# A change to a kernel

A Trainium2 kernel in raw Bass. Each change is traced through the code before it is run; then its result is given, and at the end why.

## The inputs

The reference program's inputs, by name, type and shape:

~~~text
x: float32 [1250, 1024]
src: int32 [21250]
dst: int32 [21250]
edge_weight: float32 [21250]
L0_gnn_bias: float32 [1024]
L0_ffn_enc_W: float32 [1024, 256]
L0_ffn_enc_b: float32 [256]
L0_ffn_s2c_W: float32 [256, 64]
L0_ffn_s2c_b: float32 [64]
L0_ffn_rW1: float32 [64, 64]
L0_ffn_rb1: float32 [64]
L0_ffn_rW2: float32 [64, 8]
L0_ffn_rb2: float32 [8]
L0_ffn_We1: float32 [8, 64, 128]
L0_ffn_be1: float32 [8, 128]
L0_ffn_We2: float32 [8, 128, 64]
L0_ffn_be2: float32 [8, 64]
L0_ffn_c2s_W: float32 [64, 256]
L0_ffn_c2s_b: float32 [256]
L0_ffn_dec_W: float32 [256, 1024]
L0_ffn_dec_b: float32 [1024]
L0_ffn_ln_g: float32 [1024]
L0_ffn_ln_b: float32 [1024]
L1_gnn_W: float32 [1024, 1024]
L1_gnn_b: float32 [1024]
L1_ffn_w_gate: float32 [384, 1024]
L1_ffn_w_up: float32 [384, 1024]
L1_ffn_w_down: float32 [1024, 384]
~~~

## The kernel

This version passes the check below. Parts that the changes do not touch are left out, as marked.

~~~python
from contextlib import ExitStack
import concourse.bass as bass
import numpy as np
from concourse import mybir
F32 = mybir.dt.float32
F32R = mybir.dt.float32r
BF16 = mybir.dt.bfloat16
F16 = mybir.dt.float16
I16 = mybir.dt.int16
U32 = mybir.dt.uint32
I32 = mybir.dt.int32
ALU = mybir.AluOpType
ACT = mybir.ActivationFunctionType
AX = mybir.AxisListType
RMAX = bass.bass_isa.ReduceOp.max
N = 1250
D = 1024
E = 21250
P = 125
TILES = N // P
PAIRS = TILES // 2
# ... lines 22 to 27 left out
KD = D // 128
# ... lines 29 to 33 left out
QI = 384
QC = QI // 128
PAIR = 2 * P
EPS = 1e-5
RAW = 2
LAYER0 = ("gnn_bias", "ffn_enc_W", "ffn_enc_b", "ffn_s2c_W", "ffn_s2c_b", "ffn_rW1", "ffn_rb1", "ffn_rW2",
          "ffn_rb2", "ffn_We1", "ffn_be1", "ffn_We2", "ffn_be2", "ffn_c2s_W", "ffn_c2s_b", "ffn_dec_W",
# ... lines 41 to 46 stand in the diff
        self.eng, self.sem, self.base, self.n = eng, sem, base, 0
    def __call__(self, ins):
        self.step(ins)
        self.wait()
    def step(self, ins):
# ... lines 52 to 55 left out
def sb(nc, ctx, name, shape, dt=F32):
    return ctx.enter_context(nc.sbuf_tensor(name, shape, dt))
def psum(nc, ctx, name, shape, dt=F32):
    return ctx.enter_context(nc.psum_tensor(name, shape, dt))
def sems(nc, ctx, *names):
    return [ctx.enter_context(nc.semaphore(n)) for n in names]
def build_matrices(nc, src, dst, weight, x, X, ident, WT, CT, deg, dinv, deg_dram):
    with ExitStack() as ctx:
# ... lines 64 to 67 left out
        coef = record[:, :, :].bitcast(BF16)[:, :, 4:8]
# ... lines 69 to 91 left out
        (edges_in, rows_ready, iota_ready, ident_ready, cols_turned, cols_ready, coef_ready, marks_ready,
         most_ready, table_ready, front_free, middle_free, back_free, front_ready, middle_ready, back_ready, block_built, block_copied, w_summed,
         turned, evacuated, loop_link, deg_out, deg_in, dinv_ready, x_in, diag_ready) = sems(
# ... lines 95 to 99 left out
        moved = [sems(nc, ctx, *(f"moved{par}{q}" for q in range(4))) for par in range(2)]
        dve_link, pool_link = sems(nc, ctx, "dve_link", "pool_link")
        weights_in = sems(nc, ctx, "weights_in")[0]
# ... lines 103 to 112 left out
        def _(sp):
# ... lines 114 to 119 left out
            def body(g, with_w, last):
                for par in range(2):
                    for q in range(4):
                        sp.wait_ge(block_copied, copied)
                        if q == 0:
                            sp.wait_ge(w_summed, summed)
                            sp.wait_ge(turned, read)
# ... lines 127 to 144 left out
        def _(pool):
# ... lines 146 to 158 left out
            with pool.Fori(0, WCH // 2) as g:
                for par in range(2):
# ... lines 161 to 165 left out
                    pool.tensor_tensor(out, parts[:, par, 0], parts[:, par, 1], ALU.add).then_inc(loop_link, 1)
                    pool.wait_ge(loop_link, c + 1)
                    hold(2 * par + 1)
                    pool.tensor_tensor(out, out, parts[:, par, 2], ALU.add).then_inc(w_summed, 1)
            pool.wait_ge(deg_in, 16)
            pool.tensor_scalar(deg[:, :], deg[:, :], 1.0, None, ALU.add).then_inc(pool_link, 1)
# ... lines 172 to 256 left out
        def _(pe):
# ... lines 258 to 301 left out
            def turn(g, par, per):
                for q in range(4):
                    pe.wait_ge(moved[par][q], per)
                for k in range(3):
# ... lines 306 to 309 left out
                    ins.then_inc(turned, 1)
# ... lines 311 to 322 left out
        def _(act):
            for t in range(TILES):
                act.dma_start(X[:, t], x[P * t:P * t + P, :]).then_inc(x_in, 16)
            def copy(g, k, last_pair=False):
# ... lines 327 to 332 left out
                act.activation(block_out[:, q], B[k % 2][:, 0:N], ACT.Copy,
                               accum_out=degrees[:, bass.ds(b, 1)]).then_inc(block_copied, 1)
            def evacuate(g, par):
                for k in range(3):
                    j, m = 4 * k, min(4, TILES - 4 * k)
                    act.wait_ge(turned, 6 * g + 3 * par + k + 7)
                    act.activation(CT[0:P, j:j + m, bass.ds(128 * (2 * g + par), 128)],
                                   TP[(k + par) % 2][0:P, 0:128 * m].rearrange("p (j d) -> p j d", j=m),
                                   ACT.Copy).then_inc(evacuated, 1)
# ... lines 342 to 352 left out
def wait_at(eng, sem, value):
    eng.wait_ge(sem, value)
    if not isinstance(value, int):
        eng.nop(nofuse=True)
class Steps:
    def __init__(self, eng, sem, base):
        self.eng, self.sem, self.base, self.n = eng, sem, base, 0
    def __call__(self, ins):
        ins.then_inc(self.sem, 1)
        self.n += 1
        wait_at(self.eng, self.sem, self.base + self.n)
def tile_of(X, i):
    return X[:, bass.ds(i, 1), :].rearrange("p a d -> p (a d)")
def layer0(nc, weights, X, ident, WT, scale4, shift4, deg, dinv, passes):
    (bias0, enc_W, enc_b, s2c_W, s2c_b, rW1, rb1, rW2, rb2, We1, be1, We2, be2, c2s_W, c2s_b,
     dec_W, dec_b, ln_g, ln_b) = weights
    with ExitStack() as ctx:
# ... lines 370 to 390 left out
        xT1 = sb(nc, ctx, "xT1", [128, KD, PAIR])
        xT2 = sb(nc, ctx, "xT2", [128, KD, PAIR])
# ... lines 393 to 415 left out
        mhalf = sb(nc, ctx, "mhalf2", [P, 2])
        deg_most = sb(nc, ctx, "deg_most", [P, TILES])
        most = sb(nc, ctx, "most_parts", [1, 1])
        nmean = sb(nc, ctx, "nmean", [P, 2])
        TR = [psum(nc, ctx, f"TR{i}", [128, 512]) for i in range(2)]
# ... lines 421 to 434 stand in the diff
        LAST = PAIRS - 1
        LOADS = 17
        def pairs(eng, prologue, body):
            prologue()
            with eng.Fori(0, LAST - 1) as p:
# ... lines 440 to 442 left out
        def is_first(p):
            return isinstance(p, int) and p == 0
        def fill(p, k):
            return 8 * p + 4 * (k - 1)
        block = ctx.enter_context(nc.Block())
        @block.sync
        def _(sp):
            loads = []
            def load(tile, ap, slow=False, sem=w_in):
# ... lines 452 to 455 left out
            load(bias0r[:, :], row(bias0, D), sem=rows_in)
            load(lnbr[:, :], row(ln_b, D), sem=rows_in)
# ... lines 458 to 471 left out
            load(decW[:, :, :], dec_W.rearrange("(k p) d -> p k d", p=128))
            load(decbr[:, :], row(dec_b, D))
            load(lngr[:, :], row(ln_g, D))
            assert len(loads) == LOADS + 2
            sp.wait_ge(rows_in, 32)
# ... lines 477 to 489 stand in the diff
                            ins = pe.transpose(TR[j % 2][:, at:at + P], xn[:, s, f:f + 128], ident[0:P, 0:P])
                    ins.then_inc(tr_ready, 1)
# ... lines 492 to 498 stand in the diff
                                    start=(k == 0), stop=(k == KD - 1))
                ins.then_inc(y_ready, 1)
            def use(p, u):
                wait_at(pe, f_done[u % 2], 6 * p + u // 2 + 1)
                return F[u % 2]
            def left_bank(p, u):
                wait_at(pe, f_done[u % 2], 6 * p + u // 2 + 2)
            def prologue():
                turn(0, 1)
                for part in range(4):
                    gnn(0, part)
            def body(p, n, m):
                turn(p, 2)
# ... lines 512 to 518 stand in the diff
                        ins = pe.matmul(f[:, PAIR * m:PAIR * m + PAIR], encW[:, k, 128 * m:128 * m + 128], xT2[:, k, :],
                                        start=(k == 0), stop=(k == KD - 1))
                ins.then_inc(f_ready, 1)
                if n is not None:
                    gnn(n, 0)
# ... lines 524 to 527 left out
                ins.then_inc(f_ready, 1)
# ... lines 529 to 532 left out
                pe.matmul(f[0:M1, 0:PAIR], rW1s[:, :], contT[:, :], start=True, stop=True).then_inc(f_ready, 1)
                for u in range(4):
# ... lines 535 to 538 left out
                    ins.then_inc(f_ready, 1)
# ... lines 540 to 544 left out
                ins.then_inc(f_ready, 1)
                left_bank(p, 5)
                left_bank(p, 6)
                for s in range(2):
# ... lines 549 to 552 left out
                    ins.then_inc(f_ready, 1)
                if n is not None:
                    gnn(n, 2)
                wait_at(pe, moe_ready, 2 * p + 2)
# ... lines 557 to 559 left out
                ins.then_inc(f_ready, 1)
# ... lines 561 to 567 left out
                ins.then_inc(f_ready, 1)
                left_bank(p, 11)
                for part in range(4):
                    s, half = part // 2, part % 2
                    wait_at(pe, dec_free, 4 * p + part + 1)
                    for k in range(2):
                        ins = pe.matmul(DP[half][0:P, :], spikT[:, k, P * s:P * s + P],
                                        decW[:, k, 512 * half:512 * half + 512], start=(k == 0), stop=(k == 1))
                    ins.then_inc(dec_ready, 1)
# ... lines 577 to 600 stand in the diff
                    ins = act.activation(flatT[:, m, :], f[:, PAIR * m:PAIR * m + PAIR], ACT.Sigmoid,
                                         bias=encb[:, m:m + 1])
                ins.then_inc(f_done[0], 1)
                f = computed(p, 1)
                act.activation(contT[:, :], f[0:M1, 0:PAIR], ACT.Identity, bias=s2cb[:, :]).then_inc(f_done[1], 1)
                f = computed(p, 2)
                act.activation(routT[:, :], f[0:M1, 0:PAIR], ACT.Tanh, bias=rb1s[:, :]).then_inc(f_done[0], 1)
                for u in range(4):
# ... lines 609 to 612 left out
                    ins.then_inc(f_done[(3 + u) % 2], 1)
                wait_at(act, lead_ready, p + 1)
                act.activation(share[:, :, :], lead[:, :, :], ACT.Sigmoid).then_inc(share_ready, 1)
# ... lines 616 to 619 left out
                ins.then_inc(f_done[1], 1)
                for part in range(4):
                    wait_at(act, dec_free, 4 * p + part + 3)
# ... lines 623 to 626 left out
        def _(pool):
            pool.memset(mhalf[:, :], -0.5).then_inc(consts, 1)
            pool.iota(iota8i[:, :], [[1, EX]], base=0, channel_multiplier=0).then_inc(consts, 1)
            pool.partition_all_reduce(deg_most[:, :], deg[:, :], P, RMAX).then_inc(deg_found, 1)
            pool.wait_ge(consts, 2)
# ... lines 632 to 648 left out
            def body(p, n, m):
# ... lines 650 to 654 left out
                pool.wait_ge(w_in, 16 * LOADS)
# ... lines 656 to 660 left out
                pool.tensor_scalar(nmean[:, :], mv[:, 3, :, 0], -1.0, None, ALU.mult).then_inc(pool_steps, 1)
# ... lines 662 to 669 left out
        def _(dve):
            dve.wait_ge(consts, 2)
            dve.tensor_copy(iota8[:, :], iota8i[:, :]).then_inc(consts, 1)
            dve.wait_ge(consts, 3)
            def norm(step, p, k, rows):
# ... lines 675 to 682 left out
                dve.tensor_scalar(veps[:, k], mv[:, k, :, 1], EPS, None, ALU.add).then_inc(var_ready[k], 1)
# ... lines 684 to 686 left out
            def normalise(step, p, k):
                xn = (xn1, xn2)[k - 1]
                norm(step, p, k, lambda s: tile_of(X, 2 * p + s))
                if not is_first(p):
                    wait_at(dve, tr_ready, fill(p, k) - 4)
# ... lines 692 to 695 left out
            def add_gnn(p, part):
                s, half = part // 2, part % 2
                wait_at(dve, y_ready, 4 * p + part + 1)
                if part == 0:
                    wait_at(dve, x_biased, p + 1)
                t = tile_of(X, 2 * p + s)[:, 512 * half:512 * half + 512]
                return dve.tensor_tensor(t, Y[half][0:P, :], t, ALU.add).then_inc(y_free, 1)
            def added(p):
                wait_at(dve, y_free, 4 * p + 4 + 2)
# ... lines 705 to 710 stand in the diff
                normalise(step, 1, 1)
                for part in range(4):
# ... lines 713 to 718 stand in the diff
                    add_gnn(n, 0)
                if m is not None:
                    normalise(step, m, 1)
                if n is not None:
                    add_gnn(n, 1)
                dve.wait_ge(w_in, 16 * LOADS)
                f = computed(p, 7)
                dve.tensor_tensor(logits[:, :, :], f[0:P, 0:2 * EX].rearrange("p (s e) -> p s e", s=2),
                                  rb2r[:, :].unsqueeze(1).broadcast_to([P, 2, EX]), ALU.add).then_inc(f_done[1], 1)
                wait_at(dve, f_done[1], 6 * p + 3 + 2)
# ... lines 729 to 735 left out
                dve.tensor_tensor(lead[:, :, 1], top8[:, :, 1], top8[:, :, 0], ALU.subtract).then_inc(lead_ready, 1)
                step(dve.tensor_copy(top_f[:, :, :], top_i[:, :, :]))
                wait_at(dve, share_ready, p + 1)
# ... lines 739 to 744 left out
                for s in range(2):
                    f = computed(p, 8 + s)
                    ins = dve.tensor_tensor(mixed[:, s], f[0:P, :], be2r[:, :], ALU.add).then_inc(f_done[s], 1)
                wait_at(dve, f_done[0], 6 * p + 4 + 2)
                wait_at(dve, f_done[1], 6 * p + 4 + 2)
# ... lines 750 to 753 left out
                for s in range(2):
                    dve.tensor_reduce(moe[:, s], mixed[:, s].rearrange("p (e m) -> p m e", e=EX), AX.X, ALU.add
                                      ).then_inc(moe_ready, 1)
# ... lines 757 to 759 left out
                dve.tensor_copy(moeT[:, :], f[0:M1, 0:PAIR]).then_inc(f_done[0], 1)
                if n is not None:
                    add_gnn(n, 3)
                    added(n)
                    normalise(step, n, 2)
                for part in range(4):
                    s, half = part // 2, part % 2
# ... lines 767 to 772 stand in the diff
                for s in range(2):
                    ins = apply(p, 3, s, dec[:, s, :], dec[:, s, :])
                ins.then_inc(normed, 1)
                wait_at(dve, gained, p + 1)
                wait_at(dve, x_shifted, p + 1)
# ... lines 778 to 791 left out
            dve.wait_ge(scaled, PAIRS)
def quant_view(CT):
    return CT[:, :, :].rearrange("p t d -> p (t d)").bitcast(F32)[:, 0:2 * QC * D].rearrange("p (m d) -> p m d", d=D)
class Dequantise:
    def __init__(self, nc, ctx, name, blocks):
        self.buf = sb(nc, ctx, name, [128, 3, blocks])
        self.shape = [128, blocks, 32]
        self.scales_ready, self.divided, self.rounded, self.ready = sems(
            nc, ctx, *(name + n for n in ("_scales", "_divided", "_rounded", "_ready")))
    def scales(self, dve, step, w, n):
        if not isinstance(n, int) or n > 0:
            wait_at(dve, self.ready, n)
        step(dve.tensor_reduce(self.buf[:, 0], w, AX.X, ALU.max, apply_absolute_value=True))
        step(dve.tensor_scalar(self.buf[:, 1], self.buf[:, 0], 1.0 / 7.0, 1e-12, ALU.mult, ALU.max))
        dve.reciprocal(self.buf[:, 2], self.buf[:, 1]).then_inc(self.scales_ready, 1)
# ... lines 807 to 810 left out
    def round(self, dve, step, w, n):
        wait_at(dve, self.divided, n + 1)
        step(dve.tensor_scalar(w, w, MAGIC, None, ALU.add))
        dve.tensor_scalar(w, w, -MAGIC, 7.0, ALU.add, ALU.min).then_inc(self.rounded, 1)
# ... lines 815 to 818 left out
def chunk_products(pe, out, high, low, counts, before=None):
# ... lines 820 to 822 left out
        for part in (high, low):
# ... lines 824 to 828 left out
def aggregate_rest(nc, X, CT, AG, CTf, high, low, A, value, scale4, shift4, passes):
    with ExitStack() as ctx:
        rest_steps, rest_staged, rest_done = sems(nc, ctx, "rest_steps", "rest_staged", "rest_done")
# ... lines 832 to 857 left out
        def _(pe):
            with if_needed(pe):
                with pe.Fori(0, KD) as f:
                    wait_at(pe, rest_staged, f + 1)
                    chunk_products(pe, A[0], high[:, 0], low[:, 0], CTf).then_inc(rest_done, 1)
def aggregate(nc, X, CT, w1raw, AG, scale4, shift4, passes, w_layer1, w_gate, w_up):
    with ExitStack() as ctx:
        CTf = sb(nc, ctx, "CTf", [P, TILES, N], F32R)
        high = sb(nc, ctx, "high", [P, 2, TILES, 128], F32R)
        low = sb(nc, ctx, "low", [P, 2, TILES, 128], F32R)
# ... lines 868 to 870 left out
        (w1_in, quant_in, counts_even, counts_odd, zeroed, staged_ready, agg_ready, agg_done, valued,
         high_ready, zero_steps) = sems(
            nc, ctx, "w1_in", "quant_in", "counts_even", "counts_odd", "zeroed4", "staged_ready", "agg_ready",
            "agg_done", "valued", "high_ready", "zero_steps")
        GU = quant_view(CT)
        block = ctx.enter_context(nc.Block())
        @block.sync
        def _(sp):
# ... lines 879 to 881 left out
            sp.dma_start(GU[:, 0:QC], w_gate.rearrange("(m p) d -> p m d", p=128)).then_inc(quant_in, 16)
            sp.dma_start(GU[:, QC:2 * QC], w_up.rearrange("(m p) d -> p m d", p=128)).then_inc(quant_in, 16)
# ... lines 884 to 896 left out
        def _(act):
            def value(f, par):
# ... lines 899 to 905 left out
                act.activation(high[:, par], values[:, par], ACT.Copy).then_inc(high_ready, 1)
# ... lines 907 to 910 left out
        def _(dve):
# ... lines 912 to 918 left out
            def add(f, par):
                wait_at(dve, agg_ready, f + 3)
                at = AG[:, bass.ds(f, 1), :].rearrange("p a n -> p (a n)")
                dve.tensor_tensor(at, A[par][:, 0:N], at, ALU.add).then_inc(agg_done, 1)
# ... lines 923 to 935 left out
            dve.wait_ge(agg_done, KD + 2)
        @block.tensor
        def _(pe):
            def products(f, par, before=None):
                wait_at(pe, staged_ready, f + 1 + 2)
                wait_at(pe, agg_done, f + 1)
                chunk_products(pe, A[par], high[:, par], low[:, par], CTf, before).then_inc(agg_ready, 1)
            def tile_ready(i):
                pe.wait_ge((counts_even, counts_odd)[i % 2], i // 2 + 1)
            for free in (agg_ready, agg_done, staged_ready):
                pe.sem_inc(free, 2)
# ... lines 947 to 951 left out
def layer1_gnn(nc, X, GU, w1raw, AG, dinv, scale5, shift5, largest, w_layer1, bias1):
    with ExitStack() as ctx:
        W1h = sb(nc, ctx, "W1h", [128, KD, D], F32R)
        W1l = sb(nc, ctx, "W1l", [128, KD, D], F32R)
        agh = sb(nc, ctx, "agh", [128, 2, KD, P], F32R)
        agl = sb(nc, ctx, "agl", [128, 2, KD, P], F32R)
# ... lines 958 to 965 left out
        Z = [psum(nc, ctx, f"Z{i}", [128, 512]) for i in range(4)]
        raw_in = sems(nc, ctx, *(f"raw_in{k}" for k in range(RAW)))
        (bias_in, w1_high, w1_split, ag_high, ag_split, z_ready, z_free, zeroed, var_ready, rstd_ready,
         pool_steps, first_steps, loop_steps, last_steps) = sems(
# ... lines 970 to 980 left out
        def _(sp):
            sp.dma_start(biasr[:, :], bias1.rearrange("(a n) -> a n", a=1).broadcast_to([P, D])).then_inc(bias_in, 16)
# ... lines 983 to 986 left out
            for buffer, sem in enumerate(raw_in):
                sp.wait_ge(sem, 16 * len(range(RAW + buffer, KD, RAW)))
            sp.wait_ge(bias_in, 16)
        @block.gpsimd
        def _(pool):
            pool.memset(mhalf[:, :], -0.5).then_inc(zeroed, 1)
            pool.memset(largest[:, :], 0.0).then_inc(zeroed, 1)
# ... lines 994 to 996 left out
            with pool.Fori(0, PAIRS) as g:
# ... lines 998 to 1000 left out
                pool.tensor_scalar(nmean[:, :], mv[:, :, 0], -1.0, None, ALU.mult).then_inc(pool_steps, 1)
                wait_at(pool, rstd_ready, g + 1)
                wait_at(pool, pool_steps, 2 * g + 1)
                pool.tensor_copy(scale5[:, bass.ds(2 * g, 2)], rstd[:, :])
                pool.tensor_tensor(shift5[:, bass.ds(2 * g, 2)], nmean[:, :], rstd[:, :], ALU.mult
                                   ).then_inc(pool_steps, 1)
                quant.multiply(pool, weights_of(g), g + 1)
        @block.tensor
        def _(pe):
# ... lines 1010 to 1017 stand in the diff
            for k in range(KD):
                pe.wait_ge(w1_split, k + 1)
                for part in range(4):
                    ins = products(part, k)
                    if k == KD - 1:
                        ins.then_inc(z_ready, 1)
            with pe.Fori(1, PAIRS) as g:
                for part in range(4):
                    wait_at(pe, ag_split, 2 * g + part // 2 + 1)
                    wait_at(pe, z_free, 4 * g + part + 1)
# ... lines 1028 to 1031 left out
        def _(act):
            def high(i, s):
                act.activation(agh[:, s], columns(i), ACT.Copy).then_inc(ag_high, 1)
            high(0, 0)
            high(1, 1)
            for k in range(KD):
                if k >= RAW:
                    act.wait_ge(raw_in[k % RAW], 16 * (k // RAW))
                act.activation(W1h[:, k], w1raw[:, k % RAW], ACT.Copy).then_inc(w1_high, 1)
# ... lines 1041 to 1045 left out
        def _(dve):
            def low(i, s):
                wait_at(dve, ag_high, i + 1)
                dve.tensor_tensor(agl[:, s], columns(i), agh[:, s].bitcast(F32), ALU.subtract).then_inc(ag_split, 1)
            def dense(g, s):
                for half in range(2):
                    part = 2 * s + half
                    wait_at(dve, z_ready, 4 * g + part + 1)
                    at = slice(512 * half, 512 * half + 512)
                    dve.scalar_tensor_tensor(z[:, s, at], Z[part][0:P, :], dinv[:, bass.ds(2 * g + s, 1)],
                                             biasr[:, at], ALU.mult, ALU.add).then_inc(z_free, 1)
            def body(step, g, more):
# ... lines 1058 to 1076 left out
                dve.tensor_scalar(veps[:, :], mv[:, :, 1], EPS, None, ALU.add).then_inc(var_ready, 1)
# ... lines 1078 to 1094 left out
            quant.scales(dve, step, weights_of(2 * QC - 1), 0)
            quant.round(dve, step, weights_of(2 * QC - 1), 0)
            dve.wait_ge(bias_in, 16)
            dve.wait_ge(zeroed, 2)
            with dve.Fori(0, LAST) as g:
                body(Steps(dve, loop_steps, X3_STEPS * g), g, True)
            body(Steps(dve, last_steps, 0), LAST, False)
# ... lines 1102 to 1114 stand in the diff
        sc = sb(nc, ctx, "sc", [128, 16])
        coef = sb(nc, ctx, "coef5", [P, 2, TILES])
        big2 = sb(nc, ctx, "big2", [128, 2, PAIRS])
        big3 = sb(nc, ctx, "big3", [128, 2, QC])
# ... lines 1119 to 1136 stand in the diff
        @block.gpsimd
        def _(pool):
            pool.memset(magic[:, :], MAGIC).then_inc(magic_set, 1)
            def reduce(n, a, k):
                pool.wait_ge(found, n + 1)
                pool.partition_all_reduce(red[:, a:a + k], big[:, a:a + k], 128, RMAX).then_inc(reduced, 1)
            reduce(0, 0, 1)
            quant.divide(pool, wd_blocks, 0)
            quant.multiply(pool, wd_blocks, 0)
            reduce(1, 1, 2)
            reduce(2, 3, 1)
            reduce(3, 4, 1)
# ... lines 1149 to 1161 stand in the diff
                lstep = Steps(dve, q_steps, 2 * g)
                for s in range(2):
                    ins = dve.tensor_scalar(q[:, s], tile_of(X, 2 * g + s), coef[:, 0, bass.ds(2 * g + s, 1)],
                                            coef[:, 1, bass.ds(2 * g + s, 1)], ALU.mult, ALU.add)
                lstep(ins)
                for s in range(2):
                    ins = dve.tensor_scalar(q[:, s], q[:, s], MAGIC, None, ALU.add)
                lstep(ins)
                dve.tensor_scalar(q[:, :, :].rearrange("p s d -> p (s d)"), q[:, :, :].rearrange("p s d -> p (s d)"),
                                  -MAGIC, 32767.0, ALU.add, ALU.min).then_inc(q_ready, 1)
            def measure(g):
                wait_at(dve, h_done, 3 * g + 6)
# ... lines 1174 to 1186 stand in the diff
            dve.wait_ge(measured, PAIRS)
            dve.tensor_reduce(big[:, 1:3], big2[:, :, :], AX.X, ALU.max).then_inc(found, 1)
# ... lines 1189 to 1194 stand in the diff
            gate_integers(0)
            gate_integers(1)
            for c in range(QC):
                dve.wait_ge(s_scaled, c + 1)
                s = S[:, c % 2]
                step(dve.tensor_scalar(s, s, -MAGIC, 65535.0, ALU.add, ALU.min))
                dve.scalar_tensor_tensor(G[:, c], s, 1.0 / 65536.0, G[:, c], ALU.mult, ALU.mult).then_inc(gated, 1)
# ... lines 1202 to 1206 left out
            dve.tensor_tensor(big[:, 3:4], big[:, 6:7], sc[:, 1:2], ALU.mult).then_inc(found, 1)
            for c in range(QC):
                dve.wait_ge(u_scaled, c + 1)
                step(dve.tensor_scalar(U[:, c], U[:, c], -MAGIC, 32767.0, ALU.add, ALU.min))
            dve.wait_ge(reduced, 3)
            scales(dve, step, 3, 1)
            dve.tensor_tensor(sc[:, 7:8], sc[:, 1:2], sc[:, 11:12], ALU.mult).then_inc(coef_ready, 1)
            step(dve.tensor_tensor(sc[:, 5:6], sc[:, 3:4], sc[:, 2:3], ALU.mult))
            for c in range(QC):
# ... lines 1216 to 1218 left out
                step(dve.tensor_reduce(big3[:, 1, c:c + 1], G[:, c], AX.X, ALU.max, apply_absolute_value=True))
            step(dve.tensor_reduce(big[:, 5:6], big3[:, 1], AX.X, ALU.max))
            dve.tensor_tensor(big[:, 4:5], big[:, 5:6], sc[:, 5:6], ALU.mult).then_inc(found, 1)
            dve.wait_ge(reduced, 4)
            scales(dve, step, 4, 1)
            dve.tensor_tensor(sc[:, 6:7], sc[:, 5:6], sc[:, 12:13], ALU.mult).then_inc(coef_ready, 1)
# ... lines 1225 to 1231 stand in the diff
                    t = tile_of(X, i)[:, 512 * half:512 * half + 512]
                    dve.scalar_tensor_tensor(t, O[half][0:P, :], sc[0:P, 4:5], t, ALU.mult, ALU.add
                                             ).then_inc(o_done, 1)
            quantised(0, 0)
            quantised(1, 1)
            with dve.Fori(0, PAIRS - 1) as g:
                for s in range(2):
                    add_down(2 * g + s)
                    quantised(2 * g + 2 + s, s)
            add_down(TILES - 2)
# ... lines 1242 to 1258 stand in the diff
                    act.activation(AG[:, 2 * j:2 * j + 2, bass.ds(PAIR * g, PAIR)],
                                   H[j][:, 0:2 * PAIR].rearrange("p (a n) -> p a n", a=2), ACT.Copy,
# ... lines 1261 to 1269 stand in the diff
                evacuate(g + 1, (g + 1) % 2)
# ... lines 1271 to 1277 stand in the diff
                in_steps(G[:, c], G[:, c], sc[:, 9:10]).then_inc(g_scaled, 1)
            gate_steps(0)
            gate_steps(1)
            for c in range(QC):
                act.wait_ge(g_ready, c + 1)
                if c >= 2:
                    act.wait_ge(gated, c - 1)
                act.activation(S[:, c % 2], G[:, c], ACT.Sigmoid, scale=sc[:, 1:2]).then_inc(sigmoid_done, 1)
# ... lines 1286 to 1289 left out
            for c in range(QC):
                in_steps(U[:, c], U[:, c], sc[:, 10:11]).then_inc(u_scaled, 1)
            act.wait_ge(coef_ready, 3)
            for c in range(QC):
                in_steps(G[:, c], G[:, c], sc[:, 7:8]).then_inc(g2_scaled, 1)
            act.wait_ge(coef_ready, 4)
            def down_steps(i, s):
                if not isinstance(i, int):
                    wait_at(act, oq_ready, i - 1)
                in_steps(o_magic[:, s], G[:, :, bass.ds(P * i, P)], sc[:, 6:7]).then_inc(o_scaled, 1)
# ... lines 1300 to 1305 left out
        def _(pe):
            for free, n in ((tq_done, 2), (h_done, 3), (h_ready, 3), (o_done, 2), (o_ready, 4)):
                pe.sem_inc(free, n)
            def turn_weights(w, at, fill, chunks):
                pe.wait_ge(tq_done, fill + 1)
# ... lines 1311 to 1313 left out
                ins.then_inc(tq_ready, 1)
            def turn(g):
                wait_at(pe, q_ready, g + 1)
                for j in range(Q_FILLS):
                    wait_at(pe, tq_done, W_FILLS + Q_FILLS * g + j + 1)
                    for c in range(2):
                        for s in range(2):
                            at, f = PAIR * c + P * s, 128 * (2 * j + c)
                            ins = pe.transpose(TQ[j % 2][:, at:at + P], q[:, s, f:f + 128], ident[0:P, 0:P])
                    ins.then_inc(tq_ready, 1)
            def products(g, par):
                wait_at(pe, tq_done, W_FILLS + Q_FILLS * g + Q_FILLS + 2)
                for j in range(QC):
# ... lines 1327 to 1335 stand in the diff
                    turn_weights(GU[:, m], 512 * j, 2 * m + j, 4)
            turn(0)
            with pe.Fori(0, PAIRS - 1) as g:
                turn(g + 1)
                products(g, g % 2)
            products(PAIRS - 1, (PAIRS - 1) % 2)
            pe.wait_ge(quant.ready, 1)
            for c in range(KD):
                turn_weights(wd[:, c], 0, W_FILLS + Q_FILLS * PAIRS + c, QC)
            pe.wait_ge(tq_done, W_FILLS + Q_FILLS * PAIRS + KD + 2)
            with pe.Fori(0, PAIRS) as g:
                for s in range(2):
                    wait_at(pe, oq_ready, 2 * g + s + 1)
# ... lines 1349 to 1360 stand in the diff
                    sp.nop(nofuse=True)
                    sp.dma_start(out.rearrange("(t p) d -> p t d", p=P)[:, bass.ds(2 * g + s, 1), :],
                                 X[:, bass.ds(2 * g + s, 1), :]).then_inc(stored, 16)
            sp.wait_ge(stored, 16 * TILES)
def program(nc, a, out):
    with ExitStack() as top:
        ident = sb(nc, top, "ident", [128, 128])
        X = sb(nc, top, "X", [P, TILES, D])
        CT = sb(nc, top, "CT", [128, TILES, BLOCKS * WIN], I16)
        dinv, scale4, shift4, scale5, shift5 = (
            sb(nc, top, n, [P, TILES]) for n in ("dinv", "scale4", "shift4", "scale5", "shift5"))
        largest = sb(nc, top, "largest", [128, TILES])
# ... lines 1373 to 1397 left out
~~~

## The check

Each version is built for the chip and then run in the instruction-level simulator with its race detector on. The run must end, and the outputs must be finite and agree with the reference within bounds. A version can fail by a data race, a semaphore race, a deadlock, NaN or inf, wrong values, a read of memory that it has not written, or a refusal by the build. The simulator fills memory that was never written with NaN and refuses most reads of bytes that still belong to an earlier tile.

## Change 1, to the kernel above

~~~diff
--- before.py
+++ after.py
@@ -41,6 +41,7 @@
           "ffn_dec_b", "ffn_ln_g", "ffn_ln_b")
 STEPS = 15
 COUNT_PART = 4096
+PARTS = ((0, 0), (1, 0), (0, 1))
 MAGIC = 12582912.0
 class Link:
     def __init__(self, eng, sem, base=0):
@@ -421,14 +422,15 @@
         Y = [psum(nc, ctx, f"Y{i}", [128, 512]) for i in range(2)]
         DP = [psum(nc, ctx, f"DP{i}", [128, 512]) for i in range(2)]
         F = [psum(nc, ctx, f"F{i}", [128, 512]) for i in range(2)]
-        (w_in, consts, tr_ready, tr_free, y_ready, y_free, f_ready, lead_ready, share_ready, moe_ready,
+        (w_in, consts, tr_ready, y_ready, y_free, f_ready, lead_ready, share_ready, moe_ready,
          dec_ready, dec_free, dec_done, x_biased, x_shifted, normed, gained, x2_ready, scaled, pool_steps,
          steps_first, steps_loop, steps_last, deg_found, parts_steps, rows_in) = sems(
-            nc, ctx, "w_in", "consts", "tr_ready", "tr_free", "y_ready", "y_free", "f_ready", "lead_ready",
+            nc, ctx, "w_in", "consts", "tr_ready", "y_ready", "y_free", "f_ready", "lead_ready",
             "share_ready", "moe_ready", "dec_ready", "dec_free", "dec_done", "x_biased", "x_shifted", "normed",
             "gained", "x2_ready", "scaled", "pool_steps", "steps_first", "steps_loop", "steps_last",
             "deg_found", "parts_steps", "rows_in")
         f_done = sems(nc, ctx, "f_done0", "f_done1")
+        tr_free = sems(nc, ctx, "xn1_turned", "xn2_turned")
         xn_ready = sems(nc, ctx, "xn1_ready", "xn2_ready")
         var_ready = sems(nc, ctx, *(f"var_ready{k}" for k in range(1, 5)))
         rstd_ready = sems(nc, ctx, *(f"rstd_ready{k}" for k in range(1, 5)))
@@ -477,13 +479,18 @@
             sp.wait_ge(w_in, 16 * LOADS)
         @block.tensor
         def _(pe):
-            for free, n in ((tr_free, 2), (y_free, 2), (dec_free, 2), (f_done[0], 1), (f_done[1], 1), (f_ready, 12)):
+            for free, n in ((y_free, 2), (dec_free, 2), (f_done[0], 1), (f_done[1], 1), (f_ready, 12)):
                 pe.sem_inc(free, n)
             def turn(p, k):
                 xn = (xn1, xn2)[k - 1]
                 wait_at(pe, xn_ready[k - 1], p + 1)
                 for j in range(4):
-                    wait_at(pe, tr_free, fill(p, k) + j + 1)
+                    if j >= 2:
+                        wait_at(pe, tr_free[k - 1], 4 * p + j - 1)
+                    elif k == 2:
+                        wait_at(pe, tr_free[0], 4 * p + j + 3)
+                    elif not is_first(p):
+                        wait_at(pe, tr_free[1], 4 * p + j - 1)
                     for c in range(2):
                         for s in range(2):
                             at, f = PAIR * c + P * s, 128 * (2 * j + c)
@@ -492,7 +499,7 @@
             def gnn(p, part):
                 s, half = part // 2, part % 2
                 if part == 0:
-                    wait_at(pe, tr_free, fill(p, 1) + 4 + 2)
+                    wait_at(pe, tr_free[0], 4 * p + 4)
                 wait_at(pe, y_free, 4 * p + part + 1)
                 for k in range(KD):
                     ins = pe.matmul(Y[half][0:P, :], xT1[:, k, P * s:P * s + P], WT[:, k, 512 * half:512 * half + 512],
@@ -512,7 +519,7 @@
                 if n is not None:
                     turn(n, 1)
                 pe.wait_ge(w_in, 16 * LOADS)
-                wait_at(pe, tr_free, fill(p, 2) + 4 + 2)
+                wait_at(pe, tr_free[1], 4 * p + 4)
                 f = use(p, 0)
                 for m in range(2):
                     for k in range(KD):
@@ -577,24 +584,21 @@
             pairs(pe, prologue, body)
         @block.scalar
         def _(act):
-            def evacuate(p, k):
-                if k == 2:
-                    wait_at(act, f_ready, 12 * p + 1)
-                elif not is_first(p):
+            def evacuate_xn1(p):
+                if not is_first(p):
                     wait_at(act, y_ready, 4 * p)
                 for j in range(4):
-                    wait_at(act, tr_ready, fill(p, k) + j + 1)
-                    act.activation((xT1, xT2)[k - 1][:, 2 * j:2 * j + 2, :].rearrange("p a n -> p (a n)"),
-                                   TR[j % 2][:, 0:2 * PAIR], ACT.Copy).then_inc(tr_free, 1)
+                    wait_at(act, tr_ready, fill(p, 1) + j + 1)
+                    act.activation(xT1[:, 2 * j:2 * j + 2, :].rearrange("p a n -> p (a n)"),
+                                   TR[j % 2][:, 0:2 * PAIR], ACT.Copy).then_inc(tr_free[0], 1)
             def computed(p, u):
                 wait_at(act, f_ready, 12 * p + u + 13)
                 return F[u % 2]
             def prologue():
-                evacuate(0, 1)
+                evacuate_xn1(0)
             def body(p, n, m):
-                evacuate(p, 2)
                 if n is not None:
-                    evacuate(n, 1)
+                    evacuate_xn1(n)
                 act.wait_ge(w_in, 16 * LOADS)
                 f = computed(p, 0)
                 for m in range(2):
@@ -705,6 +709,12 @@
             def computed(p, u):
                 wait_at(dve, f_ready, 12 * p + u + 13)
                 return F[u % 2]
+            def evacuate_xn2(p):
+                wait_at(dve, f_ready, 12 * p + 1)
+                for j in range(4):
+                    wait_at(dve, tr_ready, fill(p, 2) + j + 1)
+                    dve.tensor_copy(xT2[:, 2 * j:2 * j + 2, :].rearrange("p a n -> p (a n)"),
+                                    TR[j % 2][:, 0:2 * PAIR]).then_inc(tr_free[1], 1)
             def prologue():
                 step = Steps(dve, steps_first, 0)
                 normalise(step, 0, 1)
@@ -713,6 +723,7 @@
                     add_gnn(0, part)
                 added(0)
                 normalise(step, 0, 2)
+                evacuate_xn2(0)
             def body(p, n, m):
                 step = last_step if m is None else Steps(dve, steps_loop, STEPS * p)
                 if n is not None:
@@ -767,6 +778,8 @@
                     wait_at(dve, dec_ready, 4 * p + part + 1)
                     dve.tensor_tensor(dec[:, s, 512 * half:512 * half + 512], DP[half][0:P, :],
                                       decbr[:, 512 * half:512 * half + 512], ALU.add).then_inc(dec_free, 1)
+                if n is not None:
+                    evacuate_xn2(n)
                 wait_at(dve, dec_done, 4 * p + 4)
                 norm(step, p, 3, lambda s: dec[:, s, :])
                 wait_at(dve, rstd_ready[2], p + 1)
@@ -1010,8 +1023,9 @@
             pe.sem_inc(z_free, 4)
             def products(part, k):
                 s, half = part // 2, part % 2
-                for n, (a, w) in enumerate(((agh, W1h), (agl, W1h), (agh, W1l))):
-                    ins = pe.matmul(Z[part][0:P, :], a[:, s, k, :], w[:, k, 512 * half:512 * half + 512],
+                for n, (a, b) in enumerate(PARTS):
+                    ins = pe.matmul(Z[part][0:P, :], (agh, agl)[a][:, s, k, :],
+                                    (W1h, W1l)[b][:, k, 512 * half:512 * half + 512],
                                     start=(k == 0 and n == 0), stop=(k == KD - 1 and n == 2))
                 return ins
             pe.wait_ge(ag_split, 2)
@@ -1102,13 +1116,15 @@
             dve.wait_ge(quant.ready, PAIRS + 1)
 def quantised_ffn(nc, X, GU, AG, ident, scale5, shift5, largest, w_down, out):
     with ExitStack() as ctx:
-        guT = sb(nc, ctx, "guT", [128, KD, 2 * QI])
-        wd = sb(nc, ctx, "wd", [128, KD, QI])
-        wdT = sb(nc, ctx, "wdT", [128, QC, D])
+        guT = [sb(nc, ctx, n, [128, KD, 2 * QI], F32R) for n in ("guT_high", "guT_low")]
+        wd = GU[:, 0:QC, :].rearrange("p m d -> p (m d)").rearrange("p (c k) -> p c k", k=QI)
+        wdT = [w[:, 0:QC * D // (2 * QI), :].rearrange("p k n -> p (k n)").rearrange("p (k n) -> p k n", n=D)
+               for w in guT]
         q = sb(nc, ctx, "q", [P, 2, D])
-        qT = sb(nc, ctx, "qT", [128, 2, KD, PAIR])
+        qT = [sb(nc, ctx, n, [128, 2, KD, PAIR], F32R) for n in ("qT_high", "qT_low")]
         o_magic = sb(nc, ctx, "o_magic", [128, 2, QC, P])
         oq = sb(nc, ctx, "oq", [128, 2, QC, P])
+        oq_parts = [sb(nc, ctx, n, [128, 2, QC, P], F32R) for n in ("oq_high", "oq_low")]
         magic = sb(nc, ctx, "magic", [128, 1])
         big = sb(nc, ctx, "big", [128, 16])
         red = sb(nc, ctx, "red", [128, 16])
@@ -1119,18 +1135,29 @@
         TQ = [psum(nc, ctx, f"TQ{i}", [128, 512]) for i in range(2)]
         H = [psum(nc, ctx, f"H{i}", [128, 512]) for i in range(3)]
         O = [psum(nc, ctx, f"O{i}", [128, 512]) for i in range(2)]
-        (wd_in, steps, reduced, magic_set, q_ready, tq_ready, tq_done, h_ready, h_done, g_scaled, g_ready, u_scaled,
+        (wd_in, steps, reduced, magic_set, q_ready, tq_ready, tq_high, tq_done, oq_steps, h_ready, h_done, g_scaled, g_ready, u_scaled,
          sigmoid_done, s_scaled, gated, g2_scaled, o_scaled, oq_ready, o_ready, o_done, stored, q_steps,
          coef_ready, measured, found) = sems(
-            nc, ctx, "wd_in", "steps6", "reduced", "magic_set", "q_ready", "tq_ready", "tq_done", "h_ready6",
+            nc, ctx, "wd_in", "steps6", "reduced", "magic_set", "q_ready", "tq_ready", "tq_high", "tq_done",
+            "oq_steps", "h_ready6",
             "h_done", "g_scaled", "g_ready", "u_scaled", "sigmoid_done", "s_scaled", "gated", "g2_scaled",
             "o_scaled", "oq_ready", "o_ready", "o_done", "stored", "q_steps", "coef_ready", "measured", "found")
         quant = Dequantise(nc, ctx, "wd_quant", KD * QI // 32)
-        wd_blocks = wd[:, :, :].rearrange("p c k -> p (c k)").rearrange("p (b k) -> p b k", k=32)
+        wd_blocks = wd.rearrange("p c k -> p (c k)").rearrange("p (b k) -> p b k", k=32)
         G, U = AG[:, 0:QC], AG[:, QC:2 * QC]
         S = AG[:, 2 * QC:2 * QC + 2]
         W_FILLS, Q_FILLS = 4 * QC, 4
         block = ctx.enter_context(nc.Block())
+        def weight_fill(fill):
+            if fill < W_FILLS:
+                m, j = fill // 2, fill % 2
+                return [w[:, 4 * j:4 * j + 4, 128 * m:128 * m + 128] for w in guT], 4
+            c = fill - W_FILLS - Q_FILLS * PAIRS
+            return [w[:, :, 128 * c:128 * c + 128] for w in wdT], QC
+        def turned(fill, chunks):
+            return TQ[fill % 2][:, 0:128 * chunks].rearrange("p (k n) -> p k n", k=chunks)
+        def pair_fill(par, j):
+            return [t[:, bass.ds(par, 1), 2 * j:2 * j + 2, :].rearrange("p b a n -> p (b a n)") for t in qT]
         def scales(dve, step, a, n):
             step(dve.tensor_scalar(sc[:, a:a + n], red[:, a:a + n], 1.0 / 32767.0, 1e-12, ALU.mult, ALU.max))
             step(dve.reciprocal(sc[:, a + 8:a + 8 + n], sc[:, a:a + n]))
@@ -1149,13 +1176,17 @@
         @block.vector
         def _(dve):
             step = Steps(dve, steps, 0)
-            dve.tensor_reduce(big[:, 0:1], largest[:, :], AX.X, ALU.max).then_inc(found, 1)
-            dve.wait_ge(reduced, 1)
-            scales(dve, step, 0, 1)
-            for k, c in ((0, scale5), (1, shift5)):
-                ins = dve.tensor_scalar(coef[:, k], c[:, :], sc[0:P, 8:9], None, ALU.mult)
-            ins.then_inc(coef_ready, 1)
-            dve.wait_ge(coef_ready, 1)
+            def low_weights(fills):
+                for fill in fills:
+                    (high, low), chunks = weight_fill(fill)
+                    dve.wait_ge(tq_high, fill + 1)
+                    dve.tensor_tensor(low, turned(fill, chunks), high.bitcast(F32), ALU.subtract).then_inc(tq_done, 1)
+            def low_pair(g, par):
+                for j in range(Q_FILLS):
+                    high, low = pair_fill(par, j)
+                    wait_at(dve, tq_high, W_FILLS + Q_FILLS * g + j + 1)
+                    dve.tensor_tensor(low, TQ[j % 2][:, 0:2 * PAIR], high.bitcast(F32), ALU.subtract
+                                      ).then_inc(tq_done, 1)
             def integers(g):
                 if not isinstance(g, int) or g > 0:
                     wait_at(dve, tq_ready, W_FILLS + Q_FILLS * g)
@@ -1174,13 +1205,28 @@
                 dve.tensor_reduce(big2[:, :, bass.ds(g, 1)],
                                   AG[:, 0:2 * QC, bass.ds(PAIR * g, PAIR)].rearrange("p (a m) n -> p a m n", a=2),
                                   AX.XY, ALU.max, apply_absolute_value=True).then_inc(measured, 1)
+            dve.tensor_reduce(big[:, 0:1], largest[:, :], AX.X, ALU.max).then_inc(found, 1)
+            low_weights(range(W_FILLS // 2))
+            dve.wait_ge(reduced, 1)
+            scales(dve, step, 0, 1)
+            for k, c in ((0, scale5), (1, shift5)):
+                ins = dve.tensor_scalar(coef[:, k], c[:, :], sc[0:P, 8:9], None, ALU.mult)
+            ins.then_inc(coef_ready, 1)
+            dve.wait_ge(coef_ready, 1)
             integers(0)
+            low_weights(range(W_FILLS // 2, W_FILLS))
+            low_pair(0, 0)
             integers(1)
+            low_pair(1, 1)
+            integers(2)
+            with dve.Fori(1, PAIRS - 2) as g:
+                low_pair(g + 1, (g + 1) % 2)
+                integers(g + 2)
+                measure(g - 1)
+            low_pair(PAIRS - 1, (PAIRS - 1) % 2)
             dve.wait_ge(wd_in, 16)
             quant.scales(dve, step, wd_blocks, 0)
-            with dve.Fori(0, PAIRS - 2) as g:
-                integers(g + 2)
-                measure(g)
+            measure(PAIRS - 3)
             quant.round(dve, step, wd_blocks, 0)
             measure(PAIRS - 2)
             measure(PAIRS - 1)
@@ -1189,6 +1235,7 @@
             dve.wait_ge(reduced, 2)
             scales(dve, step, 1, 2)
             dve.sem_inc(coef_ready, 1)
+            low_weights(range(W_FILLS + Q_FILLS * PAIRS, W_FILLS + Q_FILLS * PAIRS + KD))
             def gate_integers(c):
                 dve.wait_ge(g_scaled, c + 1)
                 dve.tensor_scalar(G[:, c], G[:, c], -MAGIC, 32767.0, ALU.add, ALU.min).then_inc(g_ready, 1)
@@ -1225,7 +1272,11 @@
             def quantised(i, s):
                 wait_at(dve, o_scaled, i + 1)
                 wait_at(dve, o_ready, 2 * i + 2)
-                dve.tensor_scalar(oq[:, s], o_magic[:, s], -MAGIC, 32767.0, ALU.add, ALU.min).then_inc(oq_ready, 1)
+                part = Steps(dve, oq_steps, 2 * i)
+                part(dve.tensor_scalar(oq[:, s], o_magic[:, s], -MAGIC, 32767.0, ALU.add, ALU.min))
+                part(dve.tensor_copy(oq_parts[0][:, s], oq[:, s]))
+                dve.tensor_tensor(oq_parts[1][:, s], oq[:, s], oq_parts[0][:, s].bitcast(F32), ALU.subtract
+                                  ).then_inc(oq_ready, 1)
             def add_down(i):
                 for half in range(2):
                     wait_at(dve, o_ready, 2 * i + half + 1 + 4)
@@ -1242,17 +1293,16 @@
             add_down(TILES - 1)
         @block.scalar
         def _(act):
-            def evacuate_weights(target, fill, chunks):
+            def high_weights(fill):
+                (high, low), chunks = weight_fill(fill)
                 act.wait_ge(tq_ready, fill + 1)
-                act.activation(target, TQ[fill % 2][:, 0:128 * chunks].rearrange("p (k n) -> p k n", k=chunks),
-                               ACT.Copy).then_inc(tq_done, 1)
+                act.activation(high, turned(fill, chunks), ACT.Copy).then_inc(tq_high, 1)
             def evacuate(g, par):
                 if not isinstance(g, int):
                     wait_at(act, h_ready, 3 * g)
                 for j in range(Q_FILLS):
                     wait_at(act, tq_ready, W_FILLS + Q_FILLS * g + j + 1)
-                    act.activation(qT[:, bass.ds(par, 1), 2 * j:2 * j + 2, :].rearrange("p b a n -> p (b a n)"),
-                                   TQ[j % 2][:, 0:2 * PAIR], ACT.Copy).then_inc(tq_done, 1)
+                    act.activation(pair_fill(par, j)[0], TQ[j % 2][:, 0:2 * PAIR], ACT.Copy).then_inc(tq_high, 1)
             def products_out(g):
                 for j in range(QC):
                     wait_at(act, h_ready, 3 * g + j + 1 + 3)
@@ -1261,9 +1311,8 @@
                                    scale=sc[:, 0:1]).then_inc(h_done, 1)
             def in_steps(out, value, factor):
                 return act.activation(out, value, ACT.Identity, scale=factor, bias=magic[:, :])
-            for m in range(2 * QC):
-                for j in range(2):
-                    evacuate_weights(guT[:, 4 * j:4 * j + 4, 128 * m:128 * m + 128], 2 * m + j, 4)
+            for fill in range(W_FILLS):
+                high_weights(fill)
             act.wait_ge(coef_ready, 1)
             evacuate(0, 0)
             with act.Fori(0, PAIRS - 1) as g:
@@ -1271,7 +1320,7 @@
                 products_out(g)
             products_out(PAIRS - 1)
             for c in range(KD):
-                evacuate_weights(wdT[:, :, 128 * c:128 * c + 128], W_FILLS + Q_FILLS * PAIRS + c, QC)
+                high_weights(W_FILLS + Q_FILLS * PAIRS + c)
             act.wait_ge(magic_set, 1)
             act.wait_ge(coef_ready, 2)
             def gate_steps(c):
@@ -1327,9 +1376,11 @@
                     wait_at(pe, h_done, 3 * g + j + 1)
                     for m in range(2):
                         for k in range(KD):
-                            w = guT[:, k, 128 * (2 * j + m):128 * (2 * j + m) + 128]
-                            ins = pe.matmul(H[j][:, PAIR * m:PAIR * m + PAIR], w, qT[:, bass.ds(par, 1), k, :].rearrange("p a n -> p (a n)"),
-                                            start=(k == 0), stop=(k == KD - 1))
+                            for n, (a, b) in enumerate(PARTS):
+                                w = guT[a][:, k, 128 * (2 * j + m):128 * (2 * j + m) + 128]
+                                ins = pe.matmul(H[j][:, PAIR * m:PAIR * m + PAIR], w,
+                                                qT[b][:, bass.ds(par, 1), k, :].rearrange("p a n -> p (a n)"),
+                                                start=(k == 0 and n == 0), stop=(k == KD - 1 and n == 2))
                     ins.then_inc(h_ready, 1)
             for m in range(2 * QC):
                 for j in range(2):
@@ -1349,12 +1400,15 @@
                     for half in range(2):
                         wait_at(pe, o_done, 4 * g + 2 * s + half + 1)
                         for k in range(QC):
-                            ins = pe.matmul(O[half][0:P, :], oq[:, s, k, :],
-                                            wdT[:, k, 512 * half:512 * half + 512], start=(k == 0), stop=(k == QC - 1))
+                            for n, (a, b) in enumerate(PARTS):
+                                ins = pe.matmul(O[half][0:P, :], oq_parts[a][:, s, k, :],
+                                                wdT[b][:, k, 512 * half:512 * half + 512],
+                                                start=(k == 0 and n == 0), stop=(k == QC - 1 and n == 2))
                         ins.then_inc(o_ready, 1)
         @block.sync
         def _(sp):
-            sp.dma_start(wd[:, :, :], w_down.rearrange("(c p) k -> p c k", p=128)).then_inc(wd_in, 16)
+            sp.wait_ge(tq_ready, W_FILLS)
+            sp.dma_start(wd, w_down.rearrange("(c p) k -> p c k", p=128)).then_inc(wd_in, 16)
             with sp.Fori(0, PAIRS) as g:
                 for s in range(2):
                     sp.wait_ge(o_done, 4 * g + 2 * s + 2 + 2)
~~~

### Trace

1. Hunks in order.
- `PARTS` is added.
- layer0: `tr_free` becomes two semaphores, one per `xn`; PE waits are rewritten in `turn`, `gnn` and the encoder; ACT keeps only the xT1 evacuation; DVE gains `evacuate_xn2` in the prologue and after the dec adds.
- layer1: `products` loops over `PARTS`.
- quantised_ffn: `guT`, `qT`, `oq_parts` become F32R high/low pairs, `wd` a view of GU, `wdT` views of `guT`. `tq_high` and `oq_steps` are new. DVE takes the low parts and `tq_done`; its pair loop is re-staged; products use three terms; SP waits on `tq_ready` before loading `wd`.

2. TR banks. Fill j uses TR[j%2].
- `turn(0,1)`: j=0,1 do not wait; j=2 waits `tr_free[0]` 1 and j=3 waits 2, the earlier fills of those banks.
- `turn(p,2)`: j=0 waits `tr_free[0]` 4p+3, which is xn1's j=2 of pair p, same bank; j=1 waits 4p+4; j=2,3 wait `tr_free[1]` 4p+1 and 4p+2.
- `turn(n,1)` with n=p+1: j=0 waits `tr_free[1]` 4n-1=4p+3 and j=1 waits 4p+4.
- Every value names the last reader of the bank. The old pre-increment of 2 is gone, and no new constant includes it.

3. xT reads. `gnn` waits `tr_free[0]` 4p+4 and the encoder waits `tr_free[1]` 4p+4, four evacuations per pair each. Could DVE overwrite xT2 while the encoder reads it? `wait_at(dve, f_ready, 12 * p + 1)`: at p=0 it meets the initial 12; at p=1 it needs 13, the encoder fill of pair 0. xT1 keeps its `y_ready` 4p wait.

4. Can the DVE move deadlock? In body p, DVE reaches `evacuate_xn2(n)` after all four dec adds, having run `normalise(step, n, 2)`. It waits for `turn(n,2)`, the first thing in PE's next body. PE ends body p with dec parts, which need `dec_free` from those four adds, already issued. `turn(n,2)` j=0 needs `tr_free[0]` 4n+3, from `evacuate_xn1(n)` at the start of ACT's body p. That evacuation needs `turn(n,1)`, whose `tr_free[1]` 4p+4 came from `evacuate_xn2(p)`, in the prologue or previous body. Nothing in this chain waits on DVE's later work. In the last body n is None, and every evacuation has been observed by PE.

5. layer1: `(0,0),(1,0),(0,1)` gives agh·W1h, agl·W1h, agh·W1l, the former order.

6. Space in quantised_ffn, bytes per partition: X 40960; CT 25600 (ten 128-wide windows, ten tiles, two bytes); ident 512; AG 8·1250·4=40000; guT 2·24576=49152; qT 2·16000=32000; q 8192; o_magic 3000; oq 3000; oq_parts 6000; quant buffer 3·96·4=1152; locals 4+64+64+64+80+40+24=340; top vectors, with `deg` and `passes`, 284. Sum 210192, against about 208 KiB, leaving about 2,600. An 8192-byte `w1raw` still allocated would overflow. The allocation lines in `program` are left out; `w1raw` is not an argument of `quantised_ffn`, so nothing printed shows it alive. The risk remains open.

7. Views. `wd`: 3·1024=3072=8·384, matching `wd_blocks` at 96 blocks of 32. `wdT`: QC*D//(2*QI)=4 rows of 768=3072=3·1024. Both are contiguous.

8. Does the wd DMA overwrite GU while PE reads it? `sp.wait_ge(tq_ready, W_FILLS)` is 12; `tq_ready` is not pre-incremented, and fills 0..11 are precisely the transposes of GU[:,0..5]. The last read is therefore complete. DVE waits `wd_in` 16 before scaling, and PE waits `quant.ready`.

9. TQ handshake. ACT copies high and raises `tq_high`; DVE waits fill+1, subtracts from TQ and raises `tq_done`, so `tq_done` means both readers have left. PE's fill f waits f+1 with 2 initial, which is fill f-2. ACT and DVE cannot read one bank together, since DVE starts after ACT's completion and the bank's next fill needs `tq_done`. The Trainium skill's PSUM page makes simultaneous reads of a bank by ACT and DVE a collision; this order prevents it.

10. DVE staging with PAIRS=5.
- Low fills 0..5, scales, `coef_ready` 1, integers(0), low fills 6..11, low_pair(0), integers(1), low_pair(1), integers(2).
- Loop g=1: low_pair(2), integers(3), measure(0). g=2: low_pair(3), integers(4), measure(1).
- Then low_pair(4), measures 2, 3 and 4. Each index occurs once.
- integers(2) waits `tq_ready` 20, that is `turn(1)`, protecting the single q. `turn(2)` j=0 waits `tq_done` 21, 19 real, available after low_pair(1)'s third.
- measure(0) needs `h_done` 6, ACT's products_out(0). ACT reaches it after evacuate(1); PE runs products(0) before turn(2), needing `tq_done` 18, 16 real, given by low_pair(0). No cycle appears.
- low_pair(4) needs evacuate(4), after products_out(2), which needs only pairs already supplied.

11. qT reuse: evacuate(2) waits `h_ready` 6, 3 real, products(0) complete. DVE's low write follows that evacuation through `tq_high`.

12. Down weights: fills 32..39. ACT writes wdT high over guT after `products_out(4)` waited `h_ready` 18, all products. DVE low waits `tq_high` 33 and up. PE fill 34 waits `tq_done` 35, DVE's fill 32; DVE gets there after `reduced` 2, which depends on measures ACT had already served. Final `tq_done` 42 = 40+2.

13. `quantised`: `Steps(dve, oq_steps, 2 * i)` takes two increments per tile, values 2i+1 and 2i+2. The `oq_parts` slot is protected by `o_ready` 2i+2, 4 initial, so tiles through i-2 are done. The final subtract signals `oq_ready`, and the copy was waited for first.

14. Operands: each subtract has one PSUM input; high reads are bitcast to F32; both matmul operands are F32R, the moving one with free size 250 or 512, as layer1 already pairs F32R halves. H stays at 500 columns. The dropped low·low term is second order, so values should remain close.

15. Every handshake closes. The riskiest new access is the DMA into GU, closed by `sp.wait_ge(tq_ready, W_FILLS)`. The remaining doubts are the hidden allocation scope in `program` and the tolerance of the split products. A pass is forecast.

Verdict before the run: it passes the check (chance of passing: 77 in 100).

### Result

The version passed the check.

## Why change 1 passed

A near version failed with a semaphore race:

~~~text
SemaphoreRace: Activation (I-5083) increments semaphore 141:tr_free from 10 to 11 and is not ordered after PE (I-4573)'s wait for it >= 10, which can be met by DVE (I-5457) (incremented it to 10) and also by this update: on hardware the wait may pass after either.
~~~

From that version to this one (the hunks that bear on the fault; 3 others are left out):

~~~diff
--- before.py
+++ after.py
@@ -423,12 +423,13 @@
         DP = [psum(nc, ctx, f"DP{i}", [128, 512]) for i in range(2)]
         F = [psum(nc, ctx, f"F{i}", [128, 512]) for i in range(2)]
-        (w_in, consts, tr_ready, tr_free, y_ready, y_free, f_ready, lead_ready, share_ready, moe_ready,
+        (w_in, consts, tr_ready, y_ready, y_free, f_ready, lead_ready, share_ready, moe_ready,
          dec_ready, dec_free, dec_done, x_biased, x_shifted, normed, gained, x2_ready, scaled, pool_steps,
          steps_first, steps_loop, steps_last, deg_found, parts_steps, rows_in) = sems(
-            nc, ctx, "w_in", "consts", "tr_ready", "tr_free", "y_ready", "y_free", "f_ready", "lead_ready",
+            nc, ctx, "w_in", "consts", "tr_ready", "y_ready", "y_free", "f_ready", "lead_ready",
             "share_ready", "moe_ready", "dec_ready", "dec_free", "dec_done", "x_biased", "x_shifted", "normed",
             "gained", "x2_ready", "scaled", "pool_steps", "steps_first", "steps_loop", "steps_last",
             "deg_found", "parts_steps", "rows_in")
         f_done = sems(nc, ctx, "f_done0", "f_done1")
+        tr_free = sems(nc, ctx, "xn1_turned", "xn2_turned")
         xn_ready = sems(nc, ctx, "xn1_ready", "xn2_ready")
         var_ready = sems(nc, ctx, *(f"var_ready{k}" for k in range(1, 5)))
@@ -485,5 +486,10 @@
                 wait_at(pe, xn_ready[k - 1], p + 1)
                 for j in range(4):
-                    wait_at(pe, tr_free, fill(p, k) + j + 1)
+                    if j >= 2:
+                        wait_at(pe, tr_free[k - 1], 4 * p + j - 1)
+                    elif k == 2:
+                        wait_at(pe, tr_free[0], 4 * p + j + 3)
+                    elif not is_first(p):
+                        wait_at(pe, tr_free[1], 4 * p + j - 1)
                     for c in range(2):
                         for s in range(2):
@@ -585,5 +591,5 @@
                     wait_at(act, tr_ready, fill(p, 1) + j + 1)
                     act.activation(xT1[:, 2 * j:2 * j + 2, :].rearrange("p a n -> p (a n)"),
-                                   TR[j % 2][:, 0:2 * PAIR], ACT.Copy).then_inc(tr_free, 1)
+                                   TR[j % 2][:, 0:2 * PAIR], ACT.Copy).then_inc(tr_free[0], 1)
             def computed(p, u):
                 wait_at(act, f_ready, 12 * p + u + 13)
@@ -709,5 +715,5 @@
                     wait_at(dve, tr_ready, fill(p, 2) + j + 1)
                     dve.tensor_copy(xT2[:, 2 * j:2 * j + 2, :].rearrange("p a n -> p (a n)"),
-                                    TR[j % 2][:, 0:2 * PAIR]).then_inc(tr_free, 1)
+                                    TR[j % 2][:, 0:2 * PAIR]).then_inc(tr_free[1], 1)
             def prologue():
                 step = Steps(dve, steps_first, 0)
~~~

The easiest place to break was the PSUM bank handover in layer0. TR banks now have two evacuating engines: ACT copies xn1's transposes, DVE copies xn2's. The line that keeps it right is `tr_free = sems(nc, ctx, "xn1_turned", "xn2_turned")`, with each count raised by one engine and `turn` naming which count it needs.

The near version used one `tr_free`. It starts at 2, ACT's four copies of pair 0 make 6, and DVE's four make 10. For pair 1, `fill(p, k) + j + 1` with j=1 is 10, meant as DVE's last copy out of `TR[1]`. Fill j=0 has already been released at 9, so ACT may finish copying `TR[0]` and supply the tenth count while DVE still reads `TR[1]`. The message names exactly these two updates, DVE's to 10 and ACT's from 10 to 11. The PE wait is likely this one.

In this version that fill waits `tr_free[1]` at 4, which only DVE can supply. The rule comes from the message: a wait must not be satisfiable by another, unordered increment. In the original kernel ACT made every evacuation increment, in its own queue order.

On a chip. No chip run of this version is shown, and a pass in the simulator leaves that open.

The trace in hindsight. The forecast was right. Step 2 decided it by tying each wait to the engine that last read the bank, and step 4 showed that the moved copies cannot deadlock. Neither asked whether another engine could supply a count, which is the near version's fault; step 15 ranked the `wd` DMA as riskiest instead.

Step 4 is false in "need `dec_free` from those four adds": the largest wait is 4p+4 with 2 initial, so 4p+2 real increments suffice, only the first two adds of that pair. The conclusion stands. Step 14 is false in "each subtract has one PSUM input": the one in `quantised` reads `oq` and `oq_parts[0]`, both in SBUF. No subtract has two PSUM inputs, so nothing follows from it.

Step 6 rested on left-out allocations (CT's width, AG, `w1raw`'s scope). The pass settles that the build had space, and step 14's open accuracy question is settled for the check's inputs.

To carry over. When evacuation of shared PSUM banks is split between two engines, check whether each wait's count can be reached by the other engine's increments. Separate semaphores per engine let the wait name the reader that it needs.
